# A change to a kernel

A Trainium2 kernel in raw Bass. Each change is traced through the code before it is run; then its result is given, and at the end why.

## The kernel

This version passes the check below. Parts that the changes do not touch are left out, as marked.

~~~python
import math
import struct
from contextlib import ExitStack
import concourse.bass as bass
from concourse import mybir
F32 = mybir.dt.float32
BF16 = mybir.dt.bfloat16
FP16 = mybir.dt.float16
ALU = mybir.AluOpType
ACT = mybir.ActivationFunctionType
AX = mybir.AxisListType.X
P = 128
EPS = 1e-5
BANK = 512
NF4_UNITS = [-2048, -1424, -1072, -808, -584, -378, -187, 0, 163, 330, 504, 692, 904, 1152, 1480, 2048]
NF4_VALUES = [u / 2048.0 for u in NF4_UNITS]
NF4_LAST = [-0.84765625, -0.609375, -0.458984375, -0.33984375, -0.2353515625, -0.138671875,
            -0.045654296875, 0.039794921875, 0.1201171875, 0.203125, 0.291015625, 0.388671875,
            0.5, 0.640625, 0.859375]
NF4_BLOCK = 64
SCALER_BLOCK = 64
ROUND = 12582912.0
class Chain:
    def __init__(self, eng, sem, start=0):
        self.eng, self.sem, self.n = eng, sem, start
    def link(self, ins):
        self.n = self.n + 1
        ins.then_inc(self.sem, 1)
        self.eng.wait_ge(self.sem, self.n)
# ... lines 30 to 52 left out
LN_LINKS = 9
LN_CONSTS = (-0.5, 0.5, 128.0, 512 * EPS, 512.0 ** 0.5, EPS)
def wait(eng, sem, value):
    if not isinstance(value, int) or value > 0:
        eng.wait_ge(sem, value)
def weights_block(nc, T, dram, heads):
    M, WIDE = 3, 5632
    NB = WIDE // NF4_BLOCK
    SP_PARTS, SPER = 88, 2
    CHUNK = 1408
    CHUNKS = M * WIDE // CHUNK
    PER_M = WIDE // CHUNK
    PER = CHUNK // NF4_BLOCK
    SEGS = [(0, 512), (512, 512), (1024, 384)]
    STEPS = len(NF4_LAST)
    SIGNS = 6
    MORE = STEPS - SIGNS
    UNSCALED = 5
    STEP_UP = [NF4_VALUES[j + 1] - NF4_VALUES[j] for j in range(STEPS)]
    LOWEST = NF4_VALUES[0] + sum(STEP_UP[MORE:]) / 2
    TURNS = [t + 2.0 ** (math.floor(math.log2(t)) - 8) for t in NF4_LAST[MORE:]]
    T_PARTS = ((0, 6), (6, 11))
    DVE_COPIES = (1, 5, MORE - 1)
    ACT_COPIES = (0, 2, 4)
    TURNED = 24
    TURNED_IN = {8: range(0, 4), 9: range(4, 10), 10: range(10, 16), 11: range(16, 20)}
    with ExitStack() as ctx:
        sb = lambda n, s, d: ctx.enter_context(nc.sbuf_tensor(n, s, d))
        ps = lambda n, s, d: ctx.enter_context(nc.psum_tensor(n, s, d))
        sem = lambda n: ctx.enter_context(nc.semaphore(n))
# ... lines 83 to 130 left out
        def order(m):
            t = 11 if m < 2 else 4
            return dict(t=t, p=P, j=NB // t)
# ... lines 134 to 229 left out
            def ratio(i):
                dve.wait_ge(inv_ready, i + 1)
                w = blocks(wn[:, columns(i)])
                dve.tensor_tensor(w, w, spread(inv[:, parts(i)]), ALU.mult).then_inc(ratio_ready, 1)
# ... lines 234 to 241 left out
            def scale_values(i):
                dve.wait_ge(values_ready, i + 1)
                w = blocks(wn[:, columns(i)])
                dve.tensor_tensor(w, w, spread(scale[:, parts(i)]), ALU.mult).then_inc(scaled_ready, 1)
# ... lines 246 to 355 left out
            def values(i):
                act.wait_ge(acc_ready, i + 1)
                act.activation(wn[:, columns(i)], acc[i % 2][:, 0:CHUNK], ACT.Copy, bias=LOWEST).then_inc(values_ready, 1)
# ... lines 359 to 367 left out
class HeadInputs:
    SLOTS = (((0, 2), (0, 1)), ((2, 3), (1, 2))), (((0, 2), (0, 2)), ((2, 3), (0, 1)))
    D = 512
    def __init__(self, nc, ctx, T, dram, rows):
        sb = lambda n, s, d: ctx.enter_context(nc.sbuf_tensor(n, s, d))
        sem = lambda n: ctx.enter_context(nc.semaphore(n))
        D = self.D
        self.T, self.dram = T, dram
# ... lines 376 to 391 left out
    def x_arrived(self, eng, b):
        if b < 4:
            eng.wait_ge(self.x_in[b % 2], 32 * (b // 2) + 32)
        else:
            eng.wait_ge(self.x_in_pool[b % 2], 32 * (b // 2) - 32)
    def pieces_stored(self, eng, b):
        if b < 2:
            eng.wait_ge(self.pieces_out[b], 64)
        else:
            eng.wait_ge(self.pieces_out_pool[b % 2], 64 * (b // 2))
    def load_x(self, eng, b, par):
        if b >= 2:
            eng.wait_ge(self.pieces_ready, b - 1)
        done = self.x_in[par] if b < 4 else self.x_in_pool[par]
        eng.dma_start(self.xt[par][:, :], self.dram["x"][b]).then_inc(done, 16)
        eng.dma_start(self.ct[par][:, :], self.dram["ctx"][b]).then_inc(done, 16)
    def store_pieces(self, eng, b, par, turn):
        eng.wait_ge(self.pieces_ready, b + 1)
        wait(eng, self.stack_in[2 * par], turn * 64)
        wait(eng, self.stack_in[2 * par + 1], turn * 64)
        done = self.pieces_out[par] if b < 2 else self.pieces_out_pool[par]
        for side in range(2):
            for (r0, r1), (p0, p1) in self.SLOTS[side]:
                src = self.pieces[par][:, side, p0:p1, :]
                if p1 - p0 < r1 - r0:
                    src = src.to_broadcast([P, r1 - r0, self.D])
                eng.dma_start(self.dram["pieces"][par, side, :, r0:r1, :], src).then_inc(done, 16)
    def ln_stats(self, dve, b, par, turn):
        self.x_arrived(dve, b)
        dve.bn_stats(self.stats[par][:, 0, :], self.xt[par][:, :]).then_inc(self.stats_ready, 1)
    def rsqrt(self, pool, b, par):
        c = Chain(pool, self.rch)
        c.n = b * LN_LINKS
        pool.wait_ge(self.stats_ready, b + 1)
        ln_finish(pool, c, self.T, self.stats[par], 1, self.mean[par][:, :], self.rstd[par][:, :], self.tmp[par][:, :], self.rstd_ready)
# ... lines 427 to 443 left out
def channel_attention_block(nc, T, dram, heads, tokens):
    B, D = 16, 512
    H, R = 8, 16
    G = 2 * B
    ROWS = R * 3
    SUMS_AT = 12
    STEP = 8
    BANKS = 3
    ROWS_AT = 1
    AHEAD = 16
    LAG = 3
    with ExitStack() as ctx:
        sb = lambda n, s, d: ctx.enter_context(nc.sbuf_tensor(n, s, d))
        ps = lambda n, s, d: ctx.enter_context(nc.psum_tensor(n, s, d))
        sem = lambda n: ctx.enter_context(nc.semaphore(n))
        qs = [sb(f"q_stack{i}", [P, 2, D], FP16) for i in range(4)]
        ks = [sb(f"k_stack{i}", [P, 2, D], FP16) for i in range(4)]
        vt = [sb(f"v_t{i}", [P, 4, 2 * R, H], F32) for i in range(2)]
        ex = [sb(f"exp{s}", [P, 2, D], F32) for s in range(STEP)]
        sums = sb("sums", [P, P], F32)
        mixed = [sb(f"mixed{i}", [P, D], F32) for i in range(2)]
# ... lines 465 to 471 left out
        staged_in = [sem(f"staged_in{i}") for i in range(3)]
        ones_ready = sem("stack_constants_ready")
        keys_ready = sem("first_keys_cleared")
        more_keys_ready = sem("keys_cleared")
# ... lines 476 to 486 left out
        def use_t(g, s, a):
            return 17 * g + 1 + 2 * s + a + (1 if s > ROWS_AT and g < G - 1 else 0)
        def use_rows(g):
            return 17 * (g - 1) + 3 + 2 * ROWS_AT if g > 0 else 0
        def minus_64(eng, i, done):
            pair = struct.unpack("<f", struct.pack("<ee", -64.0, -64.0))[0]
            flat = ks[i][:, :, :].rearrange("p h m -> p (h m)").bitcast(F32)
            for a in range(2):
                ins = eng.memset(flat[64 * a + 32:64 * a + 64, :], pair)
            ins.then_inc(done, 1)
        @block.sync
        def _(sp):
            def stage(n, k):
                t = 4 if n != "s_w2" else 2
                sp.dma_start(staged[n][:, :].rearrange("p (t c) -> p t c", t=t),
                             dram[n].rearrange("(t p) c -> p t c", p=P)).then_inc(staged_in[k], 16)
            def load_vt(b):
                if b >= 2:
                    sp.wait_ge(mix_ready, 8 * (b - 1))
                sp.dma_start(vt[b % 2][:, :, 0:R, :], dram["ctx_v"][b].rearrange("t n c h -> n t c h")).then_inc(vt_in[b % 2], 16)
            def load_stack(g):
                b, slot = g // 2, g % 4
                heads.pieces_stored(sp, b)
                if g == 0:
                    sp.wait_ge(keys_ready, 1)
                elif g < 4:
                    sp.wait_ge(more_keys_ready, g)
                else:
                    sp.wait_ge(st_ready, use_t(g - 4, STEP - 1, 1) + 1)
                for side, dst in enumerate((qs[slot], ks[slot])):
                    heads_of = dram["pieces"][b % 2, side, 64 * (g % 2):64 * (g % 2) + 64].rearrange("(h d) r m -> h (d r) m", h=4)
                    for a in range(2):
                        sp.dma_start(dst[64 * a:64 * a + ROWS, :, :],
                                     heads_of[2 * a:2 * a + 2].rearrange("h k m -> k h m")).then_inc(stack_in[slot], 16)
            def maxima(g):
                slot = g % 4
                sp.wait_ge(st_used, use_rows(g) + 1)
                for a in range(2):
                    sp.dma_start(qs[slot][64 * a + ROWS:64 * a + ROWS + 1, :, :],
                                 mt[g % 2][8 * a:8 * a + 8, :]).then_inc(mt_in[slot], 16)
            def store_mix(g):
                sp.wait_ge(mix_used, g + 2)
                sp.dma_start(dram["mix"][g // 2, g % 2], mixed[g % 2][:, :]).then_inc(mix_out[g % 2], 16)
            load_stack(0)
            load_stack(1)
            load_vt(0)
            load_stack(2)
            load_vt(1)
            for k, n in enumerate(staged):
                stage(n, k)
            maxima(0)
            load_stack(3)
            for g in range(G):
                if g + 1 < G:
                    maxima(g + 1)
                if 0 < g < G - 3:
                    load_stack(g + 3)
                if g > 0:
                    store_mix(g - 1)
                if g % 2 == 0 and 2 <= g // 2 + 1 < B:
                    load_vt(g // 2 + 1)
                if g == SUMS_AT:
                    tokens.load_sums(sp, 0, sums)
                if g == SUMS_AT + 5:
                    tokens.store_inverse(sp, 0, sums)
            store_mix(G - 1)
            for par in range(2):
                sp.wait_ge(mix_out[par], 16 * (G // 2))
        @block.gpsimd
        def _(pool):
            for i in range(1, 4):
                minus_64(pool, i, more_keys_ready)
            pool.wait_ge(more_keys_ready, 3)
            for i in range(2):
                pool.memset(vt[i][:, :, R:2 * R, :], 1.0).then_inc(ones_ready, 1)
            def expert_weights(e):
                for n in ("e_w1", "e_w3", "e_w2"):
                    pool.dma_start(T[n][:, e, :, :], dram[n][e].rearrange("(t p) c -> p t c", p=P)).then_inc(T["experts_in"], 16)
            def shared_weights(k, n):
                pool.wait_ge(staged_in[k], 16)
                flat = T[n][:, :, :, :].rearrange("p i t c -> p i (t c)")
                pool.tensor_copy(flat[:, 0, :], staged[n][:, :]).then_inc(hch, 1)
                pool.wait_ge(hch, k + 1)
                pool.tensor_tensor(flat[:, 1, :], staged[n][:, :], flat[:, 0, :], ALU.subtract).then_inc(T["shared_ready"], 1)
            heads.store_pieces(pool, 2, 0, 1)
            heads.load_x(pool, 4, 0)
            for b in range(3, B):
                heads.rsqrt(pool, b, b % 2)
                heads.split(pool, b, b % 2, b // 2)
                heads.store_pieces(pool, b, b % 2, b // 2)
                if b + 2 < B:
                    heads.load_x(pool, b + 2, b % 2)
                if b % 2 == 1 and b // 2 - 1 < 6:
                    expert_weights(b // 2 - 1)
                if b in (5, 7, 9):
                    shared_weights((b - 5) // 2, ("s_w1", "s_w3", "s_w2")[(b - 5) // 2])
            expert_weights(6)
            expert_weights(7)
            heads.pieces_stored(pool, B - 2)
            heads.pieces_stored(pool, B - 1)
            tokens.load_rows(pool, 0, tokens.first_in)
            tokens.load_inverse(pool, 0, tokens.first_in)
            tokens.divide(pool, 0)
            for t in range(tokens.TT):
                tokens.norm.rsqrt(pool, 0, t)
        @block.vector
        def _(dve):
            def reduces(g, s0, s1):
                for s in range(s0, s1):
                    u = g * STEP + s
                    dve.wait_ge(s_ready, u + 1)
                    if s == 0 and g >= 2:
                        dve.wait_ge(st_ready, use_rows(g - 2) + 1)
                    both = mx[g % 2][:, :].rearrange("p (a c) -> p a c", a=2)[:, :, 4 * (s % 2) + s // 2:4 * (s % 2) + s // 2 + 1]
                    dve.tensor_reduce(both, sps[s % 2][:, :, :], AX, ALU.max).then_inc(s_used, 1)
            minus_64(dve, 0, keys_ready)
            for g in range(G):
                reduces(g, 0, 4)
                b = g // 2 + 2
                if g % 2 == 0 and 3 <= b < B:
                    heads.ln_stats(dve, b, b % 2, b // 2)
                if g == SUMS_AT + 3:
                    tokens.invert(dve, 0, sums)
                reduces(g, 4, STEP)
            dve.wait_ge(T["gates_ready"], 1)
            for i in range(tokens.TT + 2):
                if i < tokens.TT:
                    tokens.first_x(dve, 0, i)
                if 1 <= i < tokens.TT + 1:
                    tokens.bn(dve, 0, i - 1)
                if i >= 2:
                    tokens.norm.aggregate(dve, 0, i - 2)
            for t in range(tokens.TT):
                tokens.normal(dve, 0, t)
        @block.tensor
        def _(pe):
            def scores(g, s):
                hh, t = s % 2, s // 2
                if s == 0:
                    pe.wait_ge(stack_in[g % 4], (g // 4) * 64 + 64)
                wait(pe, s_used, g * STEP + s - 1)
                for a in range(2):
                    rows = slice(64 * a, 64 * a + ROWS)
                    ins = pe.matmul(sps[s % 2][:, a, :], qs[g % 4][rows, hh, t * P:(t + 1) * P], ks[g % 4][rows, hh, :],
                                    start=True, stop=True)
                ins.then_inc(s_ready, 1)
            def rows_of_maxima(g):
                u = use_rows(g)
                pe.wait_ge(s_used, g * STEP + STEP)
                wait(pe, st_used, u + 1 - BANKS)
                pe.matmul(stp[u % BANKS][0:16, 0:P], mx[g % 2][:, :], T["ident_64th"][:, :], start=True, stop=True).then_inc(st_ready, 1)
            def scores_t(g, s):
                hh, t = s % 2, s // 2
                if s == 0:
                    pe.wait_ge(mt_in[g % 4], (g // 4) * 32 + 32)
                wait(pe, st_used, use_t(g, s, 1) + 1 - BANKS)
                for a in range(2):
                    rows = slice(64 * a, 64 * a + ROWS + 1)
                    pe.matmul(stp[use_t(g, s, a) % BANKS][:, :], ks[g % 4][rows, hh, t * P:(t + 1) * P], qs[g % 4][rows, hh, :],
                              start=True, stop=True).then_inc(st_ready, 1)
            def mix(k):
                g, r = divmod(k, STEP)
                t, cols = r // 2, slice(256 * (r % 2), 256 * (r % 2) + 256)
                b = g // 2
                if r == 0:
                    pe.wait_ge(mix_used, g + 1)
                    if g % 2 == 0:
                        pe.wait_ge(vt_in[b % 2], (b // 2) * 16 + 16)
                if r % 2 == 0:
                    pe.wait_ge(st_used, use_t(g, 2 * t + 1, 1) + 1)
                for j in range(4):
                    ins = pe.matmul(mix_ps[32 * j:32 * j + 2 * R, cols], vt[b % 2][:, t, :, 4 * (g % 2) + j],
                                    ex[2 * t + j % 2][:, j // 2, cols], start=(r == 0), stop=(t == 3), skip_group_check=True)
                if r % 2 == 1:
                    ins.then_inc(mix_ready, 1)
            pe.wait_ge(ones_ready, 2)
            pe.wait_ge(T["ident_ready"], 3)
            for n in range(AHEAD):
                if n == STEP + 1:
                    rows_of_maxima(0)
                scores(n // STEP, n % STEP)
            for g in range(G):
                for s in range(STEP):
                    scores_t(g, s)
                    n = g * STEP + s + AHEAD
                    if s == ROWS_AT and g < G - 1:
                        rows_of_maxima(g + 1)
                    if n < G * STEP:
                        scores(n // STEP, n % STEP)
                    if g * STEP + s >= LAG:
                        mix(g * STEP + s - LAG)
            for k in range(G * STEP - LAG, G * STEP):
                mix(k)
        @block.scalar
        def _(act):
            def exps(g, s):
                if g > 0:
                    act.wait_ge(mix_ready, 4 * (g - 1) + s // 2 + 1)
                for a in range(2):
                    u = use_t(g, s, a)
                    act.wait_ge(st_ready, u + 1)
                    act.activation(ex[s][:, a, :], stp[u % BANKS][:, :], ACT.Exp, scale=0.25).then_inc(st_used, 1)
            def max_rows(g):
                u = use_rows(g)
                act.wait_ge(st_ready, u + 1)
                if g >= 2:
                    act.wait_ge(mt_in[(g - 2) % 4], ((g - 2) // 4) * 32 + 32)
                act.activation(mt[g % 2][:, :], stp[u % BANKS][0:16, 0:P], ACT.Copy).then_inc(st_used, 1)
            def copy_mix(g):
                act.wait_ge(mix_ready, g * 4 + 4)
                if g >= 2:
                    act.wait_ge(mix_out[g % 2], (g // 2) * 16)
                act.activation(mixed[g % 2][:, :], mix_ps[:, :], ACT.Copy).then_inc(mix_used, 1)
            act.activation(mixed[0][:, :], T["zeros"][:, :], ACT.Copy).then_inc(mix_used, 1)
            max_rows(0)
            for g in range(G):
                for s in range(STEP):
                    exps(g, s)
                    if s == ROWS_AT and g < G - 1:
                        max_rows(g + 1)
                    if s == 2 and g > 0:
                        copy_mix(g - 1)
            copy_mix(G - 1)
class Norm:
    TT = 4
    def __init__(self, nc, ctx, T, name):
        sb = lambda n, s, d: ctx.enter_context(nc.sbuf_tensor(f"{name}_{n}", s, d))
        sem = lambda n: ctx.enter_context(nc.semaphore(f"{name}_{n}"))
        self.T = T
        self.stats = sb("stats", [P, self.TT, 6], F32)
        self.mv = sb("mean_variance", [P, self.TT, 2], F32)
        self.tmp = sb("tmp", [P, self.TT], F32)
        self.rstd = sb("rstd", [P, self.TT], F32)
        self.bn_done = sem("bn_done")
        self.stats_done = sem("stats_done")
        self.rstd_done = sem("rstd_done")
        self.chain = sem("rsqrt_chain")
    def bn(self, dve, src, t):
        dve.bn_stats(self.stats[:, t, :], src[:, t, :]).then_inc(self.bn_done, 1)
    def aggregate(self, dve, n, t):
        dve.wait_ge(self.bn_done, n * self.TT + t + 1)
        dve.bn_aggr(self.mv[:, t, :], self.stats[:, t, :]).then_inc(self.stats_done, 1)
    def rsqrt(self, pool, n, t):
        pool.wait_ge(self.stats_done, n * self.TT + t + 1)
        const = lambda k: self.T["ln_const"][:, 4 * k:4 * k + 1]
        pool.tensor_tensor(self.tmp[:, t:t + 1], self.mv[:, t, 1:2], const(5), ALU.add).then_inc(self.chain, 1)
        pool.wait_ge(self.chain, n * self.TT + t + 1)
        pool.tensor_tensor(self.rstd[:, t:t + 1], self.tmp[:, t:t + 1], const(0), ALU.pow).then_inc(self.rstd_done, 1)
    def normal(self, dve, n, dst, src, t, done):
        dve.wait_ge(self.rstd_done, n * self.TT + t + 1)
        dve.tensor_scalar(dst[:, t, :], src[:, t, :], self.mv[:, t, 0:1], self.rstd[:, t:t + 1],
                          ALU.subtract, ALU.mult).then_inc(done, 1)
class TokenInputs:
    TT, D = 4, 512
    def __init__(self, nc, ctx, T, dram, rows):
        sb = lambda n, s, d: ctx.enter_context(nc.sbuf_tensor(n, s, d))
        sem = lambda n: ctx.enter_context(nc.semaphore(n))
        TT = self.TT
        self.T, self.dram = T, dram
# ... lines 746 to 756 left out
    def load_sums(self, sp, g, sums):
        wait(sp, self.inv_out, g * 16)
        rows = self.dram["mix"][g * self.TT:(g + 1) * self.TT].rearrange("b q (j r) m -> (b q j) r m", j=4)
        sp.dma_start(sums[:, :], rows[:, 16, :].rearrange("h (c m) -> h c m", c=4)).then_inc(self.sums_in, 16)
    def invert(self, dve, g, sums):
        dve.wait_ge(self.sums_in, g * 16 + 16)
        dve.reciprocal(sums[:, :], sums[:, :]).then_inc(self.inverted, 1)
    def rows_of(self, n, g):
        return self.dram[n][g * self.TT:(g + 1) * self.TT]
    def store_inverse(self, sp, g, sums):
        sp.wait_ge(self.inverted, g + 1)
        sp.dma_start(self.rows_of("inv", g).rearrange("b h (c m) -> (b h c) m", c=4), sums[:, :]).then_inc(self.inv_out, 16)
    def load_rows(self, eng, g, done):
        xl, ol, _ = self.bufs[g]
        eng.dma_start(xl[:, :, :], self.rows_of("x", g).rearrange("b s d -> s b d")).then_inc(done, 16)
        for h in range(8):
            r0 = 32 * (h % 4)
            eng.dma_start(ol[16 * h:16 * h + 16, :, :],
                         self.rows_of("mix", g)[:, h // 4, r0:r0 + 16, :].rearrange("b s d -> s b d")).then_inc(done, 16)
    def load_inverse(self, eng, g, done):
        sl = self.bufs[g][2]
        eng.wait_ge(self.inv_out, g * 16 + 16)
        for h in range(8):
            eng.dma_start(sl[16 * h:16 * h + 16, :, :],
                         self.rows_of("inv", g)[:, h, :].unsqueeze(0).to_broadcast([16, self.TT, self.D])).then_inc(done, 16)
    def divide(self, pool, g):
        _, ol, sl = self.bufs[g]
        pool.wait_ge(*((self.first_in, 272) if g == 0 else (self.group_in, g * 272)))
        for t in range(self.TT):
            pool.tensor_tensor(ol[:, t, :], ol[:, t, :], sl[:, t, :], ALU.mult).then_inc(self.divided, 1)
    def first_x(self, dve, g, t):
        xl, ol, _ = self.bufs[g]
        dve.wait_ge(self.divided, g * self.TT + (t + 1))
        dve.scalar_tensor_tensor(out=xl[:, t, :], in0=ol[:, t, :], scalar=self.T["gates"][:, 0:1],
                                 in1=xl[:, t, :], op0=ALU.mult, op1=ALU.add).then_inc(self.x1, 1)
    def bn(self, dve, g, t):
        dve.wait_ge(self.x1, g * self.TT + t + 1)
        self.norm.bn(dve, self.bufs[g][0], t)
    def normal(self, dve, g, t):
        self.norm.normal(dve, g, self.bufs[g][1], self.bufs[g][0], t, self.z1_done)
def tokens_block(nc, T, dram, first, rows):
    GROUPS, TT, CT = 4, 4, 4
    D, N = 512, 512
    F0 = 11
    HEADS, HD = 16, 32
    UNITS = 16
    E, HT = 8, 2
    EY = E * HT - 1 + TT
    SCALE = HD ** -0.5
    MASKED = -10000.0
    UNMASKED = 3.0e38
    BACK_AT = {3: 0, 5: 1, 9: 2}
    units_of = lambda c: range((3 * c + 1) // 2, min((3 * c + 4) // 2, UNITS))
    with ExitStack() as ctx:
        sb = lambda n, s, d: ctx.enter_context(nc.sbuf_tensor(n, s, d))
        ps = lambda n, s, d: ctx.enter_context(nc.psum_tensor(n, s, d))
        sem = lambda n: ctx.enter_context(nc.semaphore(n))
        X1 = sb("x_state1", [P, TT, D], F32)
        X2 = sb("x_state2", [P, TT, D], F32)
        Z = sb("z", [P, TT, D], F32)
        ZT = sb("z_t", [P, CT, N], F32)
        zh = sb("z_t_hi", [P, CT, N], FP16)
        zl = sb("z_t_lo", [P, CT, N], FP16)
        V = sb("v_ctx", [P, TT, D], F32)
# ... lines 821 to 845 left out
        X = [first.bufs[0][0], X1, X2, first.bufs[0][0]]
# ... lines 847 to 887 left out
            def load_v(g):
                sp.dma_start(V[:, :, :], dram["ctx"][g * TT:(g + 1) * TT].rearrange("b s d -> s b d")).then_inc(s["v_in"], 16)
            def load_k(g, b):
                sp.dma_start(kt[b % 2][:, :, :], dram["ctx_t"][g * TT + b].rearrange("(k p) s -> p k s", p=P)).then_inc(k_in[b % 2], 16)
            def store(g):
                for t in range(TT):
                    sp.wait_ge(s["res_done"], g * TT + t + 1)
                    sp.dma_start(dram["out"][g * TT + t], X[g][:, t, :]).then_inc(s["res_out"], 16)
            first.load_rows(sp, 1, first.group_in)
            first.load_sums(sp, 1, sums)
            load_v(0)
            load_k(0, 0)
            load_k(0, 1)
            first.store_inverse(sp, 1, sums)
            first.load_inverse(sp, 1, first.group_in)
            first.load_sums(sp, 2, sums)
            for g in range(GROUPS):
                if g + 2 < GROUPS:
                    first.store_inverse(sp, g + 2, sums)
                for b in (2, 3):
                    sp.wait_ge(s["s_done"], g * TT + b - 1)
                    load_k(g, b)
                if g + 1 < GROUPS:
                    for b in range(2):
                        sp.wait_ge(s["s_done"], g * TT + b + 3)
                        load_k(g + 1, b)
                    sp.wait_ge(s["o_done"], g * UNITS + UNITS)
                    load_v(g + 1)
                if g + 2 < GROUPS:
                    sp.wait_ge(s["out_done"], (g + 1) * TT + TT)
                    if g > 0:
                        sp.wait_ge(s["res_out"], 16 + 64 * g)
                    first.load_rows(sp, g + 2, first.group_in)
                    first.load_inverse(sp, g + 2, first.group_in)
                if g + 3 < GROUPS:
                    first.load_sums(sp, g + 3, sums)
                store(g)
            sp.wait_ge(s["res_out"], 16 + 64 * GROUPS)
        @block.gpsimd
        def _(pool):
            caps = Chain(pool, pch)
            caps.link(pool.memset(cap[:, :], UNMASKED))
            caps.link(pool.affine_select(out=cap[:, :], in_=cap[:, :], compare_op=ALU.is_ge, fill=MASKED,
                                      base=0, pattern=[[-1, P]], channel_multiplier=1))
            for e in range(E):
                ins = pool.memset(iota[:, :, e:e + 1], float(e))
            ins.then_inc(s["const2"], 1)
            pool.memset(pick_row[:, :], 0.0).then_inc(s["pick_ready"], 1)
            for i in range(3):
                pool.wait_ge(s["pick_ready"], i + 1)
                pool.affine_select(out=pick_row[:, :], in_=pick_row[:, :], compare_op=ALU.not_equal, fill=1.0,
                                   base=-E * i, pattern=[[-1, E]], channel_multiplier=1).then_inc(s["pick_ready"], 1)
            def lo(n, c):
                pool.wait_ge(s["hi_done"], n * F0 + c + 1)
                pool.tensor_tensor(hidden_lo[c], hf[c % 2][:, :], hidden_hi[c], ALU.subtract).then_inc(s["lo_done"], 1)
            def shift(g, u):
                pool.wait_ge(s["m_done"], g * UNITS + u + 1)
                m = sm[u % 3]
                pool.tensor_tensor(m[:, :, :], m[:, :, :], top[u % 2][:, :].unsqueeze(2).to_broadcast([P, 4, P]),
                                   ALU.subtract).then_inc(s["shifted"], 1)
            def add_attended(g, b):
                pool.wait_ge(s["mixed"], g * TT + b + 1)
                pool.tensor_tensor(X[g][:, b, :], X[g][:, b, :], Z[:, b, :], ALU.add).then_inc(s["attn_done"], 1)
            for c in range(F0):
                lo(0, c)
                if c == 4:
                    first.divide(pool, 1)
                if c >= 7:
                    first.norm.rsqrt(pool, 1, c - 7)
            for t in range(TT):
                ln2.rsqrt(pool, 0, t)
            for g in range(GROUPS):
                ffn = g + 1 < GROUPS
                for u in range(2):
                    shift(g, u)
                for c in range(F0):
                    for n, i in enumerate(units_of(c)):
                        if i + 2 < UNITS:
                            shift(g, i + 2)
                        if n == 0 and c > 0 and ffn:
                            lo(g + 1, c - 1)
                    if c in (4, 7):
                        add_attended(g, (c - 4) // 3)
                    if c == F0 - 1 and ffn:
                        lo(g + 1, c)
                    if c in (6, 8, 10):
                        ln3.rsqrt(pool, g, c // 2 - 3)
                ln3.rsqrt(pool, g, 3)
                if ffn:
                    for t in range(TT):
                        ln2.rsqrt(pool, g + 1, t)
                if g + 2 < GROUPS:
                    first.divide(pool, g + 2)
                    for t in range(TT):
                        first.norm.rsqrt(pool, g + 2, t)
        @block.vector
        def _(dve):
            c = Chain(dve, vch)
            dve.wait_ge(T["gates_ready"], 1)
            g_attn = lambda i: T["gates"][:, i:i + 1]
            g_ffn = lambda i: T["gates"][:, 2 + i:3 + i]
            def z_rests(n):
                for t in range(TT):
                    dve.wait_ge(s["t1_hi"], n * TT + t + 1)
                    dve.tensor_tensor(tile_of(zl, t), in_quarters(z1_ps[t]), tile_of(zh, t), ALU.subtract).then_inc(s["t1_free"], 1)
            def first_hidden(n, k):
                u = n * F0 + k
                dve.wait_ge(s["tanh_done"], u + 1)
                dve.scalar_tensor_tensor(out=sg[k % 2][:, :], in0=sg[k % 2][:, :], scalar=1.0, in1=a_ps[:, :],
                                         op0=ALU.add, op1=ALU.mult).then_inc(s["silu_done"], 1)
                dve.wait_ge(s["b_done"], u + 1)
                if k >= 2:
                    dve.wait_ge(s["lo_done"], u - 1)
                dve.wait_ge(s["silu_done"], u + 1)
                dve.scalar_tensor_tensor(out=hf[k % 2][:, :], in0=sg[k % 2][:, :], scalar=0.5, in1=b_ps[:, :],
                                         op0=ALU.mult, op1=ALU.mult).then_inc(s["h_done"], 1)
            def second_x(n, t):
                dve.wait_ge(s["out_done"], n * TT + t + 1)
                dve.scalar_tensor_tensor(out=X[n][:, t, :], in0=out_ps[t][:, :], scalar=g_ffn(0), in1=X[n][:, t, :],
                                         op0=ALU.mult, op1=ALU.add).then_inc(s["ffn0_done"], 1)
            def second_stats(n, t):
                dve.wait_ge(s["ffn0_done"], n * TT + t + 1)
                ln2.bn(dve, X[n], t)
            def masked(g, u):
                dve.wait_ge(s["s_done"], g * TT + u // 4 + 1)
                if u >= 3:
                    dve.wait_ge(s["p_done"], g * UNITS + u - 2)
                dve.scalar_tensor_tensor(out=sm[u % 3][:, :, :], in0=s_ps[u % 4][:, :].rearrange("p (j k) -> p j k", j=4), scalar=SCALE,
                                         in1=cap[:, :].unsqueeze(1).to_broadcast([P, 4, P]),
                                         op0=ALU.mult, op1=ALU.min).then_inc(s["s_used"], 1)
            def maximum(g, u):
                dve.wait_ge(s["s_used"], g * UNITS + u + 1)
                wait(dve, s["p_done"], g * UNITS + u - 1)
                dve.tensor_reduce(top[u % 2][:, :], sm[u % 3][:, :, :], AX, ALU.max).then_inc(s["m_done"], 1)
            def denominators(g, u):
                b, j = divmod(u, 4)
                dve.wait_ge(s["p_done"], g * UNITS + u + 1)
                dve.tensor_reduce(den[:, b, 4 * j:4 * j + 4], pr[u % 2][:, :, :], AX, ALU.add).then_inc(s["den_done"], 1)
            def copy_probs(g, u):
                v = g * UNITS + u
                dve.wait_ge(s["pt_done"], v + 1)
                wait(dve, s["o_done"], v - 1)
                dve.tensor_copy(prT[0][:, :, :], pT_ps[:, :].rearrange("p (j k) -> p j k", j=4)).then_inc(s["pt_copied"], 1)
# ... lines 1031 to 1045 left out
            def third_stats(g, b):
                dve.wait_ge(s["attn_done"], g * TT + b + 1)
                ln3.bn(dve, X[g], b)
            def step(g, i):
                if i + 2 < UNITS:
                    masked(g, i + 2)
                    maximum(g, i + 2)
                if i % 2 == 0:
                    copy_probs(g, i)
                denominators(g, i)
                b, k = divmod(i, 4)
                if k == 0 and b >= 2:
                    third_stats(g, b - 2)
                if k == 1 and b >= 2:
                    ln3.aggregate(dve, g, b - 2)
                if k == 3 and b >= 2:
                    ln3.normal(dve, g, Z, X[g], b - 2, s["z3_done"])
            def attention(g, ffn):
                if ffn:
                    z_rests(g + 1)
                if g + 2 < GROUPS:
                    first.invert(dve, g + 2, sums)
                for u in range(2):
                    masked(g, u)
                    maximum(g, u)
                for k in range(F0):
                    for n, i in enumerate(units_of(k)):
                        step(g, i)
                        if n == 0 and ffn:
                            first_hidden(g + 1, k)
                    if k in BACK_AT:
                        attended(g, BACK_AT[k])
                if ffn:
                    second_x(g + 1, 0)
                third_stats(g, 2)
                if ffn:
                    second_stats(g + 1, 0)
                ln3.aggregate(dve, g, 2)
                attended(g, 3)
                ln3.normal(dve, g, Z, X[g], 2, s["z3_done"])
                third_stats(g, 3)
                if ffn:
                    ln2.aggregate(dve, g + 1, 0)
                    second_x(g + 1, 1)
                ln3.aggregate(dve, g, 3)
                if ffn:
                    second_stats(g + 1, 1)
                ln3.normal(dve, g, Z, X[g], 3, s["z3_done"])
                if ffn:
                    second_x(g + 1, 2)
                    ln2.aggregate(dve, g + 1, 1)
                    second_stats(g + 1, 2)
                    second_x(g + 1, 3)
                    ln2.aggregate(dve, g + 1, 2)
                    second_stats(g + 1, 3)
                    ln2.aggregate(dve, g + 1, 3)
            def shared_hidden(g, k):
                dve.wait_ge(s["ssilu_done"], g * HT + (k + 1))
                dve.wait_ge(s["bs_done"], g * HT + (k + 1))
                dve.tensor_tensor(hf[k][:, :], b_ps[:, :], sg[k][:, :], ALU.mult).then_inc(s["sh_done"], 1)
# ... lines 1106 to 1198 left out
        def _(pe):
            def turned(bank_, z, t):
                for k in range(CT):
                    ins = pe.transpose(bank_[:, k * P:(k + 1) * P], z[:, t, k * P:(k + 1) * P], T["ident32"][:, :])
                return ins
            def first_turned(n):
                wait(pe, s["ffn0_done"], n * TT)
                for t in range(TT):
                    pe.wait_ge(first.z1_done, n * TT + t + 1)
                    turned(z1_ps[t], first.bufs[n][1], t).then_inc(s["t1_done"], 1)
            def second_turned(g):
                wait(pe, s["res_done"], g * TT)
                for t in range(TT):
                    pe.wait_ge(s["z2_done"], g * TT + t + 1)
                    turned(z2_ps[t], Z, t).then_inc(s["t2_done"], 1)
# ... lines 1214 to 1226 left out
            def first_a(n, k):
                if k == 0:
                    pe.wait_ge(s["t1_free"], n * TT + TT)
                else:
                    pe.wait_ge(s["silu_done"], n * F0 + k)
                first_product(n, k, a_ps, "w1T", "a_done")
            def first_b(n, k):
                if k > 0:
                    pe.wait_ge(s["h_done"], n * F0 + k)
                first_product(n, k, b_ps, "w2T", "b_done")
# ... lines 1237 to 1248 left out
            def scores(g, b):
                pe.wait_ge(k_in[b % 2], 16 * (2 * g + b // 2 + 1))
                if b > 0:
                    pe.wait_ge(s["s_used"], g * UNITS + 4 * b)
                for k in range(4):
                    for j in range(4):
                        dims = slice(HD * j, HD * j + HD)
                        ins = pe.matmul(s_ps[j][:, k * P:(k + 1) * P], ZT[dims, k, b * P:(b + 1) * P], kt[b % 2][dims, k, :],
                                        start=True, stop=True)
                ins.then_inc(s["s_done"], 1)
# ... lines 1259 to 1290 left out
            def step(g, i):
                if i % 4 == 2 and i + 2 < UNITS:
                    scores(g, i // 4 + 1)
                unit_turned(g, i)
                if i >= 1:
                    unit_mixed(g, i - 1)
            def attention(g, ffn):
                if ffn:
                    first_turned(g + 1)
                second_turned(g)
                pe.wait_ge(s["t2_free"], g * TT + TT)
                scores(g, 0)
                for k in range(F0):
                    if ffn:
                        first_a(g + 1, k)
                    for n, i in enumerate(units_of(k)):
                        step(g, i)
                        if n == 0 and ffn:
                            first_b(g + 1, k)
                    if k in BACK_AT:
                        back(g, BACK_AT[k], units_of(k)[-1])
                unit_mixed(g, UNITS - 1)
                if ffn:
                    first_out(g + 1, 0)
                back(g, 3, UNITS - 1)
                if ffn:
                    for t in range(1, TT):
                        first_out(g + 1, t)
            def y_out(h, w, first_, last, done):
                for t in range(TT):
                    for i, p in enumerate(h):
                        ins = pe.matmul(y_ps[t][:, :], p[:, t * P:(t + 1) * P], w, start=first_ and i == 0, stop=last and i == len(h) - 1)
                    if last:
                        ins.then_inc(s[done], 1)
                if done is not None and not last:
                    ins.then_inc(s[done], 1)
            def experts(g):
                third_turned(g)
                if g + 1 < GROUPS:
                    pe.wait_ge(s["ffn0_done"], (g + 1) * TT + TT)
                pe.wait_ge(s["t3_free"], g * TT + TT)
                def shared(out, w, h, k):
                    cols = slice(h * P, (h + 1) * P)
                    for i, (a, z) in enumerate(((0, zh), (0, zl), (1, zh))):
                        ins = pe.matmul(out[:, :], T[w][:, a, k, cols], z[:, k, :], start=(k == 0 and i == 0), stop=(k == CT - 1 and i == 2))
                    return ins
                for k in range(CT):
                    ins = pe.matmul(w_ps[0:E, :], T["gateT"][:, k, :], ZT[:, k, :], start=(k == 0), stop=(k == CT - 1))
                ins.then_inc(s["logits_t"], 1)
                pe.wait_ge(s["zl_done"], g * TT + TT)
                for h in range(HT):
                    for k in range(CT):
                        if h == 0 and k == CT - 1:
                            pe.wait_ge(s["logits_copied"], g + 1)
                        ins = shared(ea_ps[h], "s_w1", h, k)
                    ins.then_inc(s["as_done"], 1)
                    if h == 0:
                        for t in range(TT):
                            ins = pe.transpose(w_ps[:, t * E:(t + 1) * E], lT[:, t * P:(t + 1) * P], T["ident32"][0:E, 0:E])
                        ins.then_inc(s["logits_done"], 1)
                    if h == 1:
                        pe.wait_ge(s["sh_done"], g * HT + 1)
                    for k in range(CT):
                        ins = shared(b_ps, "s_w3", h, k)
                    ins.then_inc(s["bs_done"], 1)
                def broadcast(e):
                    if e == 0:
                        pe.wait_ge(s["rows_done"], g + 1)
                    else:
                        pe.wait_ge(s["xb_done"], g * E + e)
                    pe.matmul(w_ps[:, :], pick_row[:, e:e + 1].to_broadcast([3 * E, P]), w_rows[:, :],
                              start=True, stop=True).then_inc(s["wb_done"], 1)
                pe.wait_ge(s["pick_ready"], 4)
                pe.wait_ge(s["route_done"], g + 1)
                for t in range(TT):
                    ins = pe.transpose(wt_ps[:, t * P:(t + 1) * P], w3p[:, t, :, :].rearrange("p i e -> p (i e)"), T["ident16"][:, :])
                ins.then_inc(s["wt_done"], 1)
                for h in range(HT):
                    pe.wait_ge(s["slo_done"], g * HT + (h + 1))
                    y_out((shared_hi[h], shared_lo[h]), T["s_w2"][:, 0, h, :], h == 0, False, None)
                    y_out((shared_hi[h],), T["s_w2"][:, 1, h, :], False, False, "sy_done")
                    if h == 0:
                        broadcast(0)
                for u in range(17):
                    if u < 16:
                        e, h = divmod(u, 2)
                        if h == 0:
                            pe.wait_ge(s["xb_done"], g * E + (e + 1))
                        if u >= 2:
                            pe.wait_ge(s["esilu_done"], g * 16 + (u - 1))
                        for k in range(CT):
                            ins = pe.matmul(ea_ps[h][:, :], T["e_w1"][:, e, k, h * P:(h + 1) * P], xb[e % 2][:, k, :], start=(k == 0), stop=(k == CT - 1))
                        ins.then_inc(s["ae_done"], 1)
                        if u >= 1:
                            pe.wait_ge(s["eh_done"], g * 16 + u)
                        for k in range(CT):
                            ins = pe.matmul(b_ps[:, :], T["e_w3"][:, e, k, h * P:(h + 1) * P], xb[e % 2][:, k, :], start=(k == 0), stop=(k == CT - 1))
                        ins.then_inc(s["be_done"], 1)
                        if h == 0 and e + 1 < E:
                            broadcast(e + 1)
                    if u >= 1:
                        v = u - 1
                        pe.wait_ge(s["eh_done"], g * 16 + (v + 1))
                        y_out((hb[v % 2],), T["e_w2"][:, v // 2, v % 2, :], False, v == 15, "ey_done")
            pe.wait_ge(T["experts_in"], 16 * 24)
            pe.wait_ge(T["shared_in"], 16)
            pe.wait_ge(T["shared_ready"], 3)
            first_turned(0)
            for k in range(F0):
                first_a(0, k)
                first_b(0, k)
            for t in range(TT):
                first_out(0, t)
            for g in range(GROUPS):
                attention(g, g + 1 < GROUPS)
                experts(g)
        @block.scalar
        def _(act):
            def first_turned(n):
                for t in range(TT):
                    act.wait_ge(s["t1_done"], n * TT + t + 1)
                    act.activation(tile_of(zh, t), in_quarters(z1_ps[t]), ACT.Copy).then_inc(s["t1_hi"], 1)
            def second_turned(g):
                for t in range(TT):
                    act.wait_ge(s["t2_done"], g * TT + t + 1)
                    act.activation(tile_of(ZT, t), in_quarters(z2_ps[t]), ACT.Copy).then_inc(s["t2_free"], 1)
            def first_tanh(n, k):
                u = n * F0 + k
                act.wait_ge(s["a_done"], u + 1)
                if k >= 2:
                    act.wait_ge(s["h_done"], u - 1)
                act.activation(sg[k % 2][:, :], a_ps[:, :], ACT.Tanh, scale=0.5).then_inc(s["tanh_done"], 1)
            def first_hi(n, k):
                act.wait_ge(s["h_done"], n * F0 + k + 1)
                act.activation(hidden_hi[k], hf[k % 2][:, :], ACT.Copy).then_inc(s["hi_done"], 1)
            def probs(g, u):
                act.wait_ge(s["shifted"], g * UNITS + u + 1)
                wait(act, s["pt_done"], g * UNITS + u - 1)
                wait(act, s["den_done"], g * UNITS + u - 1)
                act.activation(pr[u % 2][:, :, :], sm[u % 3][:, :, :], ACT.Exp).then_inc(s["p_done"], 1)
            def copy_probs(g, u):
                v = g * UNITS + u
                act.wait_ge(s["pt_done"], v + 1)
                wait(act, s["o_done"], v - 1)
                act.activation(prT[1][:, :, :], pT_ps[:, :].rearrange("p (j k) -> p j k", j=4), ACT.Copy).then_inc(s["pt_copied_act"], 1)
            def copy_mixed(g, b):
                act.wait_ge(s["o_done"], g * UNITS + (4 * b + 4))
                act.activation(oT(b), o_ps[:, :], ACT.Copy).then_inc(s["ot_copied"], 1)
            def step(g, i):
                if i + 1 < UNITS:
                    probs(g, i + 1)
                if i % 2 == 1:
                    copy_probs(g, i)
                if i % 4 == 0 and i > 0:
                    copy_mixed(g, i // 4 - 1)
            def attention(g, ffn):
                if ffn:
                    first_turned(g + 1)
                second_turned(g)
                probs(g, 0)
                for k in range(F0):
                    if ffn:
                        first_tanh(g + 1, k)
                        if k > 0:
                            first_hi(g + 1, k - 1)
                    for i in units_of(k):
                        step(g, i)
                if ffn:
                    first_hi(g + 1, F0 - 1)
                copy_mixed(g, 3)
            def experts(g):
                for t in range(TT):
                    act.wait_ge(s["t3_done"], g * TT + t + 1)
                    act.activation(tile_of(zh, t), in_quarters(z3_ps[t]), ACT.Copy)
                    act.activation(tile_of(ZT, t), in_quarters(z3_ps[t]), ACT.Copy).then_inc(s["t3_free"], 1)
                act.wait_ge(s["logits_t"], g + 1)
                act.activation(lT[:, :], w_ps[0:E, :], ACT.Copy).then_inc(s["logits_copied"], 1)
                act.wait_ge(s["logits_done"], g + 1)
                act.activation(score[:, :, :], w_ps[:, 0:TT * E].rearrange("p (t e) -> p t e", t=TT), ACT.Sigmoid).then_inc(s["sig_done"], 1)
                def silu(f, ready, n, done):
                    act.wait_ge(s[ready], n)
                    act.activation(sg[f % 2][:, :], ea_ps[f % 2][:, :], ACT.Silu).then_inc(s[done], 1)
                for h in range(HT):
                    silu(h, "as_done", g * HT + (h + 1), "ssilu_done")
                    act.wait_ge(s["sh_done"], g * HT + (h + 1))
                    act.activation(shared_hi[h], hf[h][:, :], ACT.Copy).then_inc(s["shi_done"], 1)
                for u in range(16):
                    if u >= 2:
                        act.wait_ge(s["eh_done"], g * 16 + (u - 1))
                    else:
                        act.wait_ge(s["sh_done"], g * HT + (u + 1))
                    silu(u, "ae_done", g * 16 + (u + 1), "esilu_done")
            first_turned(0)
            for k in range(F0):
                first_tanh(0, k)
                if k > 0:
                    first_hi(0, k - 1)
            first_hi(0, F0 - 1)
            for g in range(GROUPS):
                attention(g, g + 1 < GROUPS)
                experts(g)
def build(nc, dram):
    with ExitStack() as ctx:
        sb = lambda n, s, d: ctx.enter_context(nc.sbuf_tensor(n, s, d))
        sem = lambda n: ctx.enter_context(nc.semaphore(n))
        T = {
            "w1T": sb("w1T", [P, 4, 1408], BF16), "w2T": sb("w2T", [P, 4, 1408], BF16), "w3T": sb("w3T", [P, 11, 512], BF16),
            "experts": sb("experts", [P, 3 * 8192], BF16),
            "s_w1": sb("s_w1", [P, 2, 4, 256], FP16), "s_w3": sb("s_w3", [P, 2, 4, 256], FP16), "s_w2": sb("s_w2", [P, 2, 2, 512], FP16),
            "gateT": sb("gateT", [P, 4, 8], F32),
            "ident16": sb("ident16", [P, P], BF16), "ident32": sb("ident32", [P, P], F32), "ident_64th": sb("ident_64th", [P, P], F32),
            "ln_const": sb("ln_const", [P, 4 * len(LN_CONSTS)], F32), "zeros": sb("zeros", [P, 512], F32),
            "gates_raw": sb("gates_raw", [P, 4], F32), "gates": sb("gates", [P, 4], F32),
            "cleared": sem("ident_cleared"), "ident_ready": sem("ident_ready"), "gates_in": sem("gates_in"),
            "gates_ready": sem("gates_ready"), "experts_in": sem("experts_in"), "shared_in": sem("shared_in"), "shared_ready": sem("shared_ready"),
        }
        for i, (n, t) in enumerate((("e_w1", 4), ("e_w3", 4), ("e_w2", 2))):
            T[n] = T["experts"][:, 8192 * i:8192 * (i + 1)].rearrange("p (e t c) -> p e t c", e=8, t=t)
        internal = lambda n, s, d: nc.dram_tensor(n, s, d, kind="Internal").ap()
        dram = dict(dram)
        dram["scalers"] = internal("scalers_dram", (3, 11264), F32)
        dram["scales"] = internal("scales_dram", (3, 11264), F32)
        dram["pieces"] = internal("pieces_dram", (2, 2, P, 3, 512), FP16)
        dram["mix"] = internal("mix_dram", (16, 2, P, 512), F32)
        dram["inv"] = internal("inv_sums_dram", (16, 8, 512), F32)
        rows = sb("tile_rows", [P, 12, 512], F32)
        tokens = TokenInputs(nc, ctx, T, dram, rows)
        with ExitStack() as until_tokens:
            heads = HeadInputs(nc, until_tokens, T, dram, rows)
# ... lines 1520 to 1522 left out
def kernel(**inputs):
# ... lines 1524 to 1528 left out
    arrays = {
# ... lines 1530 to 1534 left out
        "gate": a["L1_ffn_gate"].T, "bias": a["L1_ffn_expert_bias"],
        "e_w1": a["L1_ffn_w1"].transpose(0, 2, 1), "e_w3": a["L1_ffn_w3"].transpose(0, 2, 1), "e_w2": a["L1_ffn_w2"].transpose(0, 2, 1),
        "s_w1": a["L1_ffn_shared_w1"].T, "s_w3": a["L1_ffn_shared_w3"].T, "s_w2": a["L1_ffn_shared_w2"].T,
    }
    arrays = {n: np.ascontiguousarray(v) for n, v in arrays.items()}
    nc = bacc.Bacc("TRN2", target_bir_lowering=False, num_devices=1)
    dram = {n: nc.dram_tensor(f"in_{n}", v.shape, mybir.dt.from_np(v.dtype), kind="ExternalInput").ap() for n, v in arrays.items()}
    dram["out"] = nc.dram_tensor("out", (16, 128, 512), F32, kind="ExternalOutput").ap()
# ... lines 1543 to 1546 left out
~~~

## The check

Each version is built for the chip and then run in the instruction-level simulator with its race detector on. The run must end, and the outputs must be finite and agree with the reference within bounds. A version can fail by a data race, a semaphore race, a deadlock, NaN or inf, wrong values, a read of memory that it has not written, or a refusal by the build. The simulator fills memory that was never written with NaN and refuses most reads of bytes that still belong to an earlier tile. The race detector takes semaphore waits and drains, with what follows from them, as order. Queue order serves between TensorE's matmuls and transposes, except in the row-tile case below; on another engine it does not order a compute instruction's write after an earlier compute instruction's read, whatever the distance. It also counts as data races, when nothing orders them, two engines on one PSUM bank and 32-partition quadrant, reads included; two matmuls from different row tiles of one tiling mode into one bank and quadrant; and two Pool instructions in which different Q7 cores both read or both write the same 16 partitions, the cores being counted from each operand's start partition. A wait on an engine's compute instruction covers its earlier compute instructions. Most reads of SBUF or PSUM bytes last written under another tensor's name are refused, padding included.

## Change 1, to the kernel above

~~~diff
--- before.py
+++ after.py
@@ -559,9 +559,6 @@
             pool.wait_ge(more_keys_ready, 3)
             for i in range(2):
                 pool.memset(vt[i][:, :, R:2 * R, :], 1.0).then_inc(ones_ready, 1)
-            def expert_weights(e):
-                for n in ("e_w1", "e_w3", "e_w2"):
-                    pool.dma_start(T[n][:, e, :, :], dram[n][e].rearrange("(t p) c -> p t c", p=P)).then_inc(T["experts_in"], 16)
             def shared_weights(k, n):
                 pool.wait_ge(staged_in[k], 16)
                 flat = T[n][:, :, :, :].rearrange("p i t c -> p i (t c)")
@@ -576,12 +573,8 @@
                 heads.store_pieces(pool, b, b % 2, b // 2)
                 if b + 2 < B:
                     heads.load_x(pool, b + 2, b % 2)
-                if b % 2 == 1 and b // 2 - 1 < 6:
-                    expert_weights(b // 2 - 1)
                 if b in (5, 7, 9):
                     shared_weights((b - 5) // 2, ("s_w1", "s_w3", "s_w2")[(b - 5) // 2])
-            expert_weights(6)
-            expert_weights(7)
             heads.pieces_stored(pool, B - 2)
             heads.pieces_stored(pool, B - 1)
             tokens.load_rows(pool, 0, tokens.first_in)
@@ -659,7 +652,6 @@
                                     ex[2 * t + j % 2][:, j // 2, cols], start=(r == 0), stop=(t == 3), skip_group_check=True)
                 if r % 2 == 1:
                     ins.then_inc(mix_ready, 1)
-            pe.wait_ge(ones_ready, 2)
             pe.wait_ge(T["ident_ready"], 3)
             for n in range(AHEAD):
                 if n == STEP + 1:
@@ -673,6 +665,8 @@
                         rows_of_maxima(g + 1)
                     if n < G * STEP:
                         scores(n // STEP, n % STEP)
+                    if g * STEP + s == LAG:
+                        pe.wait_ge(ones_ready, 2)
                     if g * STEP + s >= LAG:
                         mix(g * STEP + s - LAG)
             for k in range(G * STEP - LAG, G * STEP):
@@ -1423,6 +1417,9 @@
             def first_hi(n, k):
                 act.wait_ge(s["h_done"], n * F0 + k + 1)
                 act.activation(hidden_hi[k], hf[k % 2][:, :], ACT.Copy).then_inc(s["hi_done"], 1)
+            def expert_weights(e):
+                for n in ("e_w1", "e_w3", "e_w2"):
+                    act.dma_start(T[n][:, e, :, :], dram[n][e].rearrange("(t p) c -> p t c", p=P)).then_inc(T["experts_in"], 16)
             def probs(g, u):
                 act.wait_ge(s["shifted"], g * UNITS + u + 1)
                 wait(act, s["pt_done"], g * UNITS + u - 1)
@@ -1455,6 +1452,8 @@
                             first_hi(g + 1, k - 1)
                     for i in units_of(k):
                         step(g, i)
+                    if g == 0 and k < E:
+                        expert_weights(k)
                 if ffn:
                     first_hi(g + 1, F0 - 1)
                 copy_mixed(g, 3)
~~~

### Trace

1. Hunks in order.
 - Hunk 1 drops `expert_weights` from the Pool program of `channel_attention_block`; it touches `T["experts"]` and `T["experts_in"]`.
 - Hunk 2 drops its Pool calls, for e = 0..5 in the loop over b and then 6 and 7.
 - Hunk 3 drops `pe.wait_ge(ones_ready, 2)` at the head of that block's PE program.
 - Hunk 4 puts the same wait just before `mix(0)`, at `g * STEP + s == LAG`.
 - Hunk 5 defines `expert_weights` in the scalar program of `tokens_block`, issuing with `act.dma_start`.
 - Hunk 6 calls it in `attention` for `g == 0 and k < E`.

2. Does the moved `ones_ready` wait still precede every read of the ones? The ones are written by `pool.memset(vt[i][:, :, R:2 * R, :], 1.0).then_inc(ones_ready, 1)` for i = 0, 1. They are read only by `mix`, through `vt[b % 2][:, t, :, 4 * (g % 2) + j]`. At g=0, s=0..2 the test `g * STEP + s >= LAG` is false. At s=3 the wait for 2 comes first and `mix(0)` follows. At g=1, s=0 the value is 8, so no new wait runs, but PE has already passed it. The epilogue runs k = 253..255, later still. That order is closed by the new line itself.

3. Did the old early wait also cover the -64 rows in `ks`? `scores_t` reads `ROWS + 1` = 49 rows, and row 48 of each half comes from `minus_64`. For slots 1..3, Pool clears and increments `more_keys_ready`; SP does `sp.wait_ge(more_keys_ready, g)` before its DMAs, and PE waits `stack_in`. Slot 0 goes through `keys_ready` from the Vector engine. The chain memset, SP wait, DMA, `stack_in`, PE holds without `ones_ready`. The identity has its own wait, `T["ident_ready"], 3`, which stays.

4. Do the remaining Pool instructions lean on the removed DMAs? The `expert_weights` calls held no wait, and `shared_weights` counts `hch` and `staged_in`, neither raised by them. `load_rows`, `load_inverse` and `divide` count `first_in` to 272. No count in this block moves.

5. Is the new issue legal? An ACT queue DMA is a hardware-generated one, and the Trainium skill says such queues do plain copies but no casts. Destination is BF16; the dtype of `dram["e_w1"]` is made in left-out lines of `kernel`, so nothing is concluded on a cast. Count: 8 experts times 3 DMAs times 16 = 384, for e = k = 0..7 out of F0 = 11 trips, so all eight are issued if the loop is reached.

6. Who waits on `experts_in`? In the PE program of `tokens_block`, before anything else, stands `pe.wait_ge(T["experts_in"], 16 * 24)`, which is 384. No hunk touches that line. Only after it, and `shared_in` and `shared_ready`, comes `first_turned(0)`, whose transposes do `.then_inc(s["t1_done"], 1)`.

7. Can ACT reach the new DMAs before PE passes? Its program starts with `first_turned(0)`, whose first line is `act.wait_ge(s["t1_done"], n * TT + t + 1)`, that is `t1_done >= 1`. After that come eleven trips of `first_tanh(0, k)`, each waiting `a_done`, which PE raises through `first_a`. Next is `attention(0, True)`: it opens with `first_turned(1)`, where `t1_done >= 5` is needed, then `second_turned(0)` on `t2_done`, then `probs(0, 0)`. The first `expert_weights(0)` comes only after `step` has run for k = 0. ACT executes in program order, so its DMAs sit behind the wait for `t1_done` 1.

8. Do other increments break the circle? PE holds at `experts_in` = 0 against 384; ACT holds at `t1_done` = 0 against 1. The printed program has only the `expert_weights` increments on `experts_in`; those 24 DMAs made exactly the 384 that the earlier version waited for. Any increment in a left-out line would be extra to that sum. `t1_done` rises only in the PE `first_turned`. Vector then stops in `z_rests(0)`-style waits on `t1_hi`, and Pool in `lo(0, 0)` on `hi_done`. The circle is PE to ACT to PE and holds on every schedule.

9. Ranking. The wait moves in the channel block close by steps 2 to 4, and that block runs through. No unordered access was found before the stop. The certain fault is the untouched PE wait for 384, which precedes the work that lets ACT issue the 24 loads. The forecast is a hang at the start of `tokens_block`.

Verdict before the run: it deadlocks (chance of passing: 2 in 100).

### Result

The version was refused by the build.

~~~text
ValueError: only gpsimd can initiate dmas that cast (dtypes that differ, or float32r to float32r), but attempted to cast in_=AP(tensor=DRamTensorHandle(name='in_e_w1', shape=VecI64([8, 512, 256]), dtype=dt.float32, base_partition=0, manual_sbuf_range=None, manual_base_name=None, donated_from=None), offset=0, ap=[[256, 128], [32768, 4], [1, 256]], const_val=None, runtime_checks=(), dep_tracking_offset=None) to out=AP(tensor=SBTensorHandle(name='experts', shape=VecI64([128, 24576]), dtype=dt.bfloat16, base_partition=0, manual_sbuf_range=None, manual_base_name=None, donated_from=None), offset=0, ap=[[24576, 128], [256, 4], [1, 256]], const_val=None, runtime_checks=(), dep_tracking_offset=None)
  line 1401, in tokens_block: @block.scalar
  line 1489, in _: attention(g, g + 1 < GROUPS)
  line 1456, in attention: expert_weights(k)
  line 1422, in expert_weights: act.dma_start(T[n][:, e, :, :], dram[n][e].rearrange("(t p) c -> p t c", p=P)).then_inc(T["experts_in"], 16)
~~~

## Trying a fix

The message refuses `act.dma_start` in `expert_weights` for `e_w1`: source `in_e_w1` is float32, destination `experts` is bfloat16, and only gpsimd may issue a casting DMA. Hunks 5 and 6 put it on the scalar queue. `e_w3` and `e_w2` write the same BF16 tensor, so they likely fail alike; all three must move. Step 5 of the trace left the source dtype open. Pool in `tokens_block` can issue all 24 loads during attention of g=0, keeping the intended postponement. That alone would hang: PE waits `T["experts_in"]` for 16 * 24 = 384 before `first_turned(0)`, while Pool's first `lo(0, 0)` needs PE's products. The wait belongs before the first `e_w1` read in `experts(0)`. It must stay 384, since DMAs finish in any order.

~~~diff
--- before.py
+++ after.py
@@ -932,4 +932,7 @@
                 pool.affine_select(out=pick_row[:, :], in_=pick_row[:, :], compare_op=ALU.not_equal, fill=1.0,
                                    base=-E * i, pattern=[[-1, E]], channel_multiplier=1).then_inc(s["pick_ready"], 1)
+            def expert_weights(e):
+                for n in ("e_w1", "e_w3", "e_w2"):
+                    pool.dma_start(T[n][:, e, :, :], dram[n][e].rearrange("(t p) c -> p t c", p=P)).then_inc(T["experts_in"], 16)
             def lo(n, c):
                 pool.wait_ge(s["hi_done"], n * F0 + c + 1)
@@ -967,4 +970,6 @@
                     if c in (6, 8, 10):
                         ln3.rsqrt(pool, g, c // 2 - 3)
+                    if g == 0 and c < E:
+                        expert_weights(c)
                 ln3.rsqrt(pool, g, 3)
                 if ffn:
@@ -1371,4 +1376,6 @@
                         if h == 0:
                             pe.wait_ge(s["xb_done"], g * E + (e + 1))
+                            if g == 0 and e == 0:
+                                pe.wait_ge(T["experts_in"], 16 * 24)
                         if u >= 2:
                             pe.wait_ge(s["esilu_done"], g * 16 + (u - 1))
@@ -1387,5 +1394,4 @@
                         pe.wait_ge(s["eh_done"], g * 16 + (v + 1))
                         y_out((hb[v % 2],), T["e_w2"][:, v // 2, v % 2, :], False, v == 15, "ey_done")
-            pe.wait_ge(T["experts_in"], 16 * 24)
             pe.wait_ge(T["shared_in"], 16)
             pe.wait_ge(T["shared_ready"], 3)
@@ -1418,7 +1424,4 @@
                 act.wait_ge(s["h_done"], n * F0 + k + 1)
                 act.activation(hidden_hi[k], hf[k % 2][:, :], ACT.Copy).then_inc(s["hi_done"], 1)
-            def expert_weights(e):
-                for n in ("e_w1", "e_w3", "e_w2"):
-                    act.dma_start(T[n][:, e, :, :], dram[n][e].rearrange("(t p) c -> p t c", p=P)).then_inc(T["experts_in"], 16)
             def probs(g, u):
                 act.wait_ge(s["shifted"], g * UNITS + u + 1)
@@ -1453,6 +1456,4 @@
                     for i in units_of(k):
                         step(g, i)
-                    if g == 0 and k < E:
-                        expert_weights(k)
                 if ffn:
                     first_hi(g + 1, F0 - 1)
~~~

Pool may cast, and it issues eight times three loads in g=0 with no wait of their own, so 384 is reached while PE runs attention. PE waits for that total before its first matmul on `e_w1`; later expert reads follow in its program. The remaining risk is a left-out line that leaned on the early `experts_in` wait or uses the `experts` bytes meanwhile, which seems unlikely. Chance of passing: 88 in 100.

The patched version passed the check.

The run confirms both halves together: Pool issues the casting loads, and PE waits for 384 later. Neither was tested alone, and the patched version was not run on a chip. It cures the fault and gives up only issue from the scalar queue. "384 is reached while PE runs attention" is not assured: only issue is placed there. Loads before Pool's first `lo(0, 0)` would let PE's early wait stay.

## Why change 1 failed

The rule that decides the case is that only gpsimd may issue a DMA that converts between dtypes. The Trainium skill's DMA page states it: cast during DMA is SWDGE only, and a DMA issued from ACT is HWDGE. Before the change the same operands went through `pool.dma_start`, which met the rule. The build applies it while instructions are still being made, before any semaphore is simulated.

On a chip. The build refuses this version, so no program exists and nothing reaches a chip.

The trace in hindsight. Step 5 stopped short. It recalled that the ACT queue does no casts and read the BF16 destination, then left the source dtype open, and the forecast ignored it. The dtype of the source comes from left-out lines, but the printed code gave a strong sign: the kernel before the change put this DMA on Pool, the queue that casts, and no printed line converts the weights on the way. `mybir.dt.from_np(v.dtype)` carries the array's dtype across.

Steps 6 to 8 describe a circular wait that holds by the printed lines. No run reached it, because the build refused first. The patched version does not have it. Step 9 ranked this hang first, although a build refusal precedes it.

Step 8 names `z_rests(0)`, whose call is not among the printed lines. `first_a(0, 0)` waits for `t1_free` 4, which the printed code raises only through `z_rests`, so such a call is inferred.

To carry over. When a change moves a DMA from the Pool queue to SP or ACT, compare the dtypes of source and destination first, since only Pool may issue a casting DMA (by the message, float32r to float32r counts as one too) and the build refuses it before any wait matters.
